# A change to a kernel

A Trainium2 kernel in raw Bass. Each change is traced through the code before it is run; then its result is given, and at the end why.

## The inputs

The reference program's inputs, by name, type and shape:

~~~text
L0_attn_a_x: float32 [16, 256, 128]
L0_attn_a_W_qkv: float32 [128, 6144]
L0_attn_a_W_out: float32 [1024, 128]
L0_attn_b_w_kv_down: float32 [128, 128]
L0_attn_b_w_kv_up: float32 [128, 2048]
L0_attn_b_w_q: float32 [128, 1024]
L0_attn_b_w_out: float32 [1024, 128]
L0_ffn_Wg: float32 [128, 8]
L0_ffn_bg: float32 [8]
L0_ffn_W1: float32 [8, 128, 256]
L0_ffn_b1: float32 [8, 256]
L0_ffn_W2: float32 [8, 256, 128]
L0_ffn_b2: float32 [8, 128]
L0_ffn_gamma: float32 [128]
L0_ffn_beta: float32 [128]
L1_attn_a_Wq: float32 [128, 128]
L1_attn_a_bq: float32 [128]
L1_attn_a_Wk: float32 [128, 128]
L1_attn_a_bk: float32 [128]
L1_attn_a_Wv: float32 [128, 128]
L1_attn_a_bv: float32 [128]
L1_attn_a_Wo: float32 [128, 128]
L1_attn_a_bo: float32 [128]
L1_attn_a_Whel: float32 [16, 64, 8]
L1_attn_a_bhel: float32 [16, 64]
L1_attn_b_Wv: float32 [128, 128]
L1_attn_b_Wo: float32 [128, 128]
L1_attn_b_Wg: float32 [16, 128]
L1_attn_b_Wb: float32 [16, 128]
L1_ffn_gate_w: float32 [8, 128]
L1_ffn_shared_gate: float32 [256, 128]
L1_ffn_shared_up: float32 [256, 128]
L1_ffn_shared_down: float32 [128, 256]
L1_ffn_r_gate: float32 [8, 256, 128]
L1_ffn_r_up: float32 [8, 256, 128]
L1_ffn_r_down: float32 [8, 128, 256]
~~~

## The kernel

This version passes the check below. Parts that the changes do not touch are left out, as marked.

~~~python
from contextlib import ExitStack
import concourse.bass as bass
from concourse import mybir
F32 = mybir.dt.float32
BF16 = mybir.dt.bfloat16
I32 = mybir.dt.int32
ACT = mybir.ActivationFunctionType
ALU = mybir.AluOpType
AX = mybir.AxisListType
P = 128
BATCH = 16
SEQ = 256
TOK = BATCH * SEQ
TILES = TOK // P
HEADS = 16
PAIRS = HEADS // 2
STEPS = PAIRS * BATCH
TRI = 3 * P
EXPERTS = 8
# ... lines 20 to 22 left out
def reached(eng, sem, count):
    if not isinstance(count, int) or count > 0:
        eng.wait_ge(sem, count)
def skewed(eng, steps, lag, body, unroll=2):
# ... lines 27 to 41 left out
def live(n, steps):
    return not isinstance(n, int) or 0 <= n < steps
def turns(eng, count):
    yield 0
    with eng.Fori(1, count) as i:
        yield i
# ... lines 48 to 50 left out
    def sb(self, name, shape, dt=F32):
        return self.ctx.enter_context(self.nc.sbuf_tensor(f"{self.name}_{name}", shape, dt))
    def bank(self, name, shape=(P, 512), dt=F32):
        return self.ctx.enter_context(self.nc.psum_tensor(f"{self.name}_{name}", list(shape), dt))
    def sem(self, name):
        s = self.nc.alloc_semaphore(f"{self.name}_{name}")
        self.sems.append(s)
        return s
# ... lines 59 to 67 left out
        def sb(name, shape, dt=F32):
            return ctx.enter_context(nc.sbuf_tensor(name, shape, dt))
        self.X = sb("X", [P, TILES, P])
        self.XN = sb("XN", [P, TILES, P])
        self.XNT = sb("XNT", [P, TOK])
        self.ident = sb("ident", [P, P])
# ... lines 74 to 79 left out
        def sb(name, shape, dt=F32):
            return ctx.enter_context(nc.sbuf_tensor(name, shape, dt))
# ... lines 82 to 84 left out
        self.before = sb("rt_before", [P, P])
# ... lines 86 to 96 left out
        loaded, zeroed, made = ph.sem("loaded"), ph.sem("zeroed"), ph.sem("made")
        filled, same_ok, spread, cut = (ph.sem(x) for x in ("filled", "same_ok", "spread", "cut"))
        with nc.Block() as block:
            @block.sync
            def _(sp):
                sp.dma_start(sh.X[:], x.rearrange("b (h p) c -> p (b h) c", p=P)).then_inc(loaded, 16)
                sp.wait_ge(loaded, 16)
# ... lines 104 to 140 left out
            def _(dve):
                dve.wait_ge(made, 3)
                nc.vector.tensor_reduce(rt.same[:], sh.ident[:].rearrange("p (t e) -> p e t", e=EXPERTS), AX.X,
                                        ALU.add).then_inc(same_ok, 1)
                dve.wait_ge(same_ok, 1)
                for c in range(2):
                    nc.vector.tensor_copy(rt.earlier[:, c, :].rearrange("p (t e) -> p t e", e=EXPERTS),
                                          rt.same[:].unsqueeze(1).broadcast_to([P, TILES, EXPERTS])).then_inc(spread, 1)
# ... lines 149 to 178 left out
        turned = ph.bank("turned", (P, 4, 512))
        stats, chain, sqrt_in, sqrt_done = ph.sem("stats"), ph.sem("chain"), ph.sem("sqrt_in"), ph.sem("sqrt_done")
        normed, turn, evac = ph.sem("normed"), ph.sem("turn"), ph.sem("evac")
        with nc.Block() as block:
            @block.vector
            def _(dve):
                tile_statistics(nc, dve, st, sh.X, stats)
                row_statistics(nc, dve, st, mean, rstd, work, chain, sqrt_in, sqrt_done)
                for g in range(G):
                    for t in range(4 * g, 4 * g + 4):
                        ins = nc.vector.tensor_scalar(sh.XN[:, t, :], sh.X[:, t, :], mean[:, t:t + 1], rstd[:, t:t + 1],
                                                      ALU.subtract, ALU.mult)
                    ins.then_inc(normed, 1)
            @block.scalar
            def _(act):
                act.wait_ge(sqrt_in, 1)
                nc.scalar.activation(work[:, 6, :], work[:, 5, :], ACT.Sqrt).then_inc(sqrt_done, 1)
                for g in range(G):
                    act.wait_ge(turn, g + 1)
                    nc.scalar.activation(sh.XNT[:, g * 512:(g + 1) * 512], turned[:, g % 4, :], ACT.Copy).then_inc(evac, 1)
            @block.tensor
            def _(pe):
                for g in range(G):
                    pe.wait_ge(normed, g + 1)
                    reached(pe, evac, g - 3)
                    for i in range(4):
                        ins = nc.tensor.transpose(turned[:, g % 4, i * P:(i + 1) * P], sh.XN[:, 4 * g + i, :], sh.ident[:])
                    ins.then_inc(turn, 1)
def lookahead_attention(nc, sh, rt, empty, W_qkv, W_out):
    D = 64
    SCALE = D ** -0.5
# ... lines 210 to 220 left out
        gated, minus = ph.sb("gated", [P, 2, TRI]), ph.sb("minus", [P, 2, TRI])
# ... lines 222 to 228 left out
        projected, kept = ph.sem("projected"), ph.sem("kept")
        look_mm, term_mm, score_mm, su_mm, turned, out_mm, y_mm = (
            ph.sem(x) for x in ("look_mm", "term_mm", "score_mm", "su_mm", "turned", "out_mm", "y_mm"))
        th_look_ok, th_su_ok, exp_ok, heads_ok = (ph.sem(x) for x in ("th_look_ok", "th_su_ok", "exp_ok", "heads_ok"))
        look_ok, term_ok, gated_ok, minus_ok, inv_ok, prob_ok, probT_ok, added = (
            ph.sem(x) for x in ("look_ok", "term_ok", "gated_ok", "minus_ok", "inv_ok", "prob_ok", "probT_ok", "added"))
# ... lines 235 to 330 left out
                def turn(n, h):
                    pe.wait_ge(prob_ok, 2 * n + h + 1)
                    if not isinstance(n, int) or n + 1 < STEPS:
                        pe.wait_ge(term_ok, 2 * (n + 1) + h + 1)
                    for b in range(3):
                        ins = nc.tensor.transpose(term_turn[:, h, b * P:(b + 1) * P], prob[:, h, b * P:(b + 1) * P],
                                                  sh.ident[:])
                    ins.then_inc(turned, 1)
# ... lines 339 to 495 left out
def latent_attention(nc, sh, hw, w_down, w_up, w_q, w_out):
    SCALE = 64 ** -0.5
    HD = HEADS * 64
    CHUNKS = TOK // 512
# ... lines 500 to 510 left out
        proj, ps_score, ps_turn = (ph.bank(x, (P, 2, 512)) for x in ("proj", "ps_score", "ps_turn"))
# ... lines 512 to 587 left out
                def turn(n, h):
                    pe.wait_ge(prob_ok, 2 * n + h + 1)
                    reached(pe, probT_ok, 2 * n + h - 1)
                    for b in range(3):
                        ins = nc.tensor.transpose(ps_turn[:, h, b * P:(b + 1) * P], prob[:, h, b * P:(b + 1) * P],
                                                  sh.ident[:])
                    ins.then_inc(turned, 1)
# ... lines 595 to 709 left out
def top2_mixture(nc, sh, rt, slots, name, Wg, bg, W1, b1, W2, b2, gamma, beta):
    E, F = EXPERTS, 256
    CHUNKS = TOK // 512
    ROUTED = rt.tiles2
    PARTS = ((0, 4), (4, 20), (20, ROUTED))
    with Phase(nc, name) as ph:
# ... lines 716 to 723 left out
        gateT = ph.sb("gateT", [E, TOK])
        amount = ph.sb("amount", [P, 2, P])
        padded = ph.sb("padded", [P, E], I32)
        prod = ph.sb("prod", [P, E, E])
        ends, base = ph.sb("ends", [P, E]), ph.sb("base", [P, E])
        place, slot = ph.sb("place", [P, 2, TILES]), ph.sb("slot", [P, 2, TILES], U32)
# ... lines 730 to 755 left out
        with nc.Block() as block:
# ... lines 757 to 913 left out
            def _(dve):
                wide = [P, TILES, E]
                count = [0]
# ... lines 917 to 1011 left out
            def _(act):
                act.wait_ge(sqrt_in, 1)
                nc.scalar.activation(work[:, 6, :], work[:, 5, :], ACT.Sqrt).then_inc(sqrt_done, 1)
def routed_mixture(nc, sh, ew, rt, slots, name, gate_w):
    E, F = EXPERTS, 256
    CHUNKS = TOK // 512
    ROUTED = rt.tiles
    PARTS = ((0, 4), (4, 16), (16, ROUTED))
    with Phase(nc, name) as ph:
# ... lines 1021 to 1025 left out
        prod = ph.sb("prod", [P, E, E])
        ends, base = ph.sb("ends", [P, E]), ph.sb("base", [P, E])
        place = ph.sb("place", [P, TILES])
        slot = ph.sb("slot", [P, TILES], U32)
# ... lines 1030 to 1035 left out
        th, gu, hid = ph.sb("th", [P, 2, 512]), ph.sb("gu", [P, 2, 512]), ph.sb("hid", [P, 2, 2, 512])
# ... lines 1037 to 1042 left out
        (home_ok, x_mm, x_ok, both_mm, rth_ok, rgu_ok, rhid_ok, h_mm, h_ok, y_mm, y_ok, summed) = (
            ph.sem(x) for x in ("home_ok", "x_mm", "x_ok", "both_mm", "rth_ok", "rgu_ok", "rhid_ok", "h_mm", "h_ok",
                                "y_mm", "y_ok", "summed"))
# ... lines 1046 to 1051 left out
        with nc.Block() as block:
# ... lines 1053 to 1203 left out
            def _(dve):
                wide = [P, TILES, E]
                count = [0]
# ... lines 1207 to 1260 left out
                def gated(j):
# ... lines 1262 to 1286 left out
        def sb(name):
            return ctx.enter_context(nc.sbuf_tensor(name, [P, 18, P], F32))
        self.gate, self.up, self.down = sb("gateT"), sb("upT"), sb("downT")
def load_experts(nc, sh, ew, shared_gate, shared_up, shared_down, r_gate, r_up, r_down):
    with Phase(nc, "ew") as ph:
        raw = ph.sb("raw", [P, 3, 18, P])
        bank = ph.bank("bank", (P, 2, 512))
        turned, kept = ph.sem("turned"), ph.sem("kept")
# ... lines 1295 to 1307 left out
            def _(pe):
                for n, (_, m, i) in enumerate(groups):
                    pe.wait_ge(loaded[m], 32)
                    reached(pe, kept, n - 1)
                    for b in range(3):
                        ins = nc.tensor.transpose(bank[:, n % 2, b * P:(b + 1) * P], raw[:, m, i + b, :], sh.ident[:])
                    ins.then_inc(turned, 1)
            @block.scalar
            def _(act):
                for n, (dst, m, i) in enumerate(groups):
                    act.wait_ge(turned, n + 1)
                    nc.scalar.activation(dst[:, i:i + 3, :].rearrange("p b c -> p (b c)"), bank[:, n % 2, 0:3 * P],
                                         ACT.Copy).then_inc(kept, 1)
                act.wait_ge(kept, len(groups))
class HelicalWeights:
    LOADS = 8 + 4 * HEADS
    def __init__(self, nc, ctx, Wq, bq, Wk, bk, Wv, bv, Wo, bo, Whel, bhel):
        def sb(name, shape):
            return ctx.enter_context(nc.sbuf_tensor(f"hw_{name}", shape, F32))
# ... lines 1327 to 1333 left out
    def clear(self, nc, pool, zeroed, picked):
# ... lines 1335 to 1337 left out
        for z in range(2):
            for c1 in range(2):
                for j in range(2):
                    view = self.pick[:, z, c1, 64 * j:64 * j + 64].rearrange("p (u c d) -> p u c d", c=2, d=8)[:, :, c1, :]
                    nc.gpsimd.affine_select(out=view, in_=view, compare_op=ALU.not_equal, fill=1.0,
                                            base=-16 * z - 8 * j, pattern=[[-32, 4], [-1, 8]],
                                            channel_multiplier=1).then_inc(picked, 1)
# ... lines 1345 to 1361 left out
def helical_attention(nc, sh, hw):
    HD, HX = 8, 64
    TURNS = STEPS // 2
    UNITS = 4
    HALF = SEQ // 2
    DOT = (HX // 2) / HD ** 0.5
    SCALE = 0.5 / (HX // 2)
    LIFT = 1024.0
    with Phase(nc, "la") as ph:
# ... lines 1371 to 1377 left out
        with Phase(nc, "ls") as ps:
# ... lines 1379 to 1381 left out
            turned, kept, q_mm, q_ok, s_mm, s_ok, v_mm, v_ok = (ps.sem(x) for x in (
                "turned", "kept", "q_mm", "q_ok", "s_mm", "s_ok", "v_mm", "v_ok"))
            CH = TOK // 512
            with nc.Block() as block:
                blocks = [raw[:, i, :] for i in range(4)] + [hel[:, half, c, :] for half in range(2) for c in range(2)]
                @block.tensor
                def _(pe):
                    def turn(g):
                        reached(pe, kept, g - 1)
                        for i in range(4):
                            ins = nc.tensor.transpose(bank[:, g % 2, i * P:(i + 1) * P], blocks[4 * g + i], sh.ident[:])
                        ins.then_inc(turned, 1)
# ... lines 1394 to 1410 left out
                    for side in range(2):
                        pairs = qk[:, side, :].rearrange("p (b s c) -> p b s c", b=BATCH, c=2)
# ... lines 1413 to 1423 left out
                def _(act):
# ... lines 1425 to 1432 left out
                    for n in range(16):
                        act.wait_ge(s_mm, n + 1)
                        side, half, g = n // 8, n // 4 % 2, n % 4
# ... lines 1436 to 1444 left out
                def _(dve):
                    for c in range(CH):
                        dve.wait_ge(v_mm, c + 1)
                        nc.vector.tensor_tensor(v[:, 4 * c:4 * c + 4, :],
                                                bank[:, c % 2, :].rearrange("p (t c) -> p t c", t=4),
                                                bvb[:].unsqueeze(1).broadcast_to([P, 4, P]), ALU.add).then_inc(v_ok, 1)
        with Phase(nc, "lm") as ps:
            KINDS = 4
            GROUP = 4
# ... lines 1454 to 1458 left out
            unit = ps.sb("unit", [P, 2, 2, 2, 2, HALF])
# ... lines 1460 to 1465 left out
            ps_hel, ps_turn = (ps.bank(x, (P, 2, 512)) for x in ("ps_hel", "ps_turn"))
# ... lines 1467 to 1477 left out
            def move_out(eng, g, i, sem):
# ... lines 1479 to 1481 left out
                to = (heads, totals)[side][head * HD:(head + 1) * HD, bass.ds(g * GROUP * SEQ, GROUP * SEQ)]
# ... lines 1483 to 1491 left out
            with nc.Block() as block:
                @block.sync
                def _(sp):
# ... lines 1495 to 1501 left out
                    def stage(m, b, z):
# ... lines 1503 to 1505 left out
                    def turn(g, i):
# ... lines 1507 to 1523 left out
                def _(pool):
                    def values(o, k):
# ... lines 1526 to 1550 left out
                def _(pe):
# ... lines 1552 to 1580 left out
                    def turn(o, u):
# ... lines 1582 to 1624 left out
                def _(act):
# ... lines 1626 to 1645 left out
                    def keep_out(w, k):
                        act.wait_ge(out_mm, w + 1)
                        to = out_cols(k, w // 4, 1)
# ... lines 1649 to 1716 left out
        with Phase(nc, "lo") as ps:
            CH = TOK // 512
            logs = ps.sb("logs", [P, 2, 512])
            bank = ps.bank("bank", (P, 2, 512))
            log_ok, inv_ok, normed, y_mm, shifted, added, moved, moved_too = (ps.sem(x) for x in (
                "log_ok", "inv_ok", "normed", "y_mm", "shifted", "added", "moved", "moved_too"))
            with nc.Block() as block:
                @block.sync
                def _(sp):
                    for i in range(MOVES - 1, MOVES // 2 - 1, -1):
                        move_out(sp, GROUPS - 1, i, moved)
                @block.gpsimd
                def _(pool):
                    for c in range(CH):
                        x = sh.X[:, 4 * c:4 * c + 4, :]
                        nc.gpsimd.tensor_tensor(x, x, bob[:].unsqueeze(1).broadcast_to([P, 4, P]), ALU.add
                                                ).then_inc(shifted, 1)
                @block.scalar
                def _(act):
                    for i in range(MOVES // 2):
                        move_out(act, GROUPS - 1, i, moved_too)
                    for c in range(CH):
# ... lines 1739 to 1744 left out
                        nc.scalar.activation(totals[:, cols], logs[:, c % 2, :], ACT.Exp, scale=-1.0).then_inc(inv_ok, 1)
                @block.vector
                def _(dve):
                    for c in range(CH + 1):
# ... lines 1749 to 1755 left out
                        if c > 0:
                            dve.wait_ge(y_mm, c)
                            dve.wait_ge(shifted, c)
                            x = sh.X[:, 4 * c - 4:4 * c, :]
                            nc.vector.tensor_tensor(x, x, bank[:, (c - 1) % 2, :].rearrange("p (t c) -> p t c", t=4), ALU.add
                                                    ).then_inc(added, 1)
                @block.tensor
                def _(pe):
                    for c in range(CH):
# ... lines 1765 to 1769 left out
                        ins.then_inc(y_mm, 1)
def token_projection(nc, sh, name, src, w, bias):
    CH = TOK // 512
    with Phase(nc, name) as ps:
        bank, ps_y = ps.bank("bank", (P, 2, 512)), ps.bank("ps_y", (P, 2, 512))
        srcT = ps.sb("srcT", [P, 2, 512])
        turned, kept, y_mm, biased, added = (ps.sem(x) for x in ("turned", "kept", "y_mm", "biased", "added"))
        with nc.Block() as block:
            @block.tensor
            def _(pe):
                for c in range(CH):
                    reached(pe, kept, c - 1)
                    for i in range(4):
                        ins = nc.tensor.transpose(bank[:, c % 2, i * P:(i + 1) * P], src[:, 4 * c + i, :], sh.ident[:])
                    ins.then_inc(turned, 1)
                    pe.wait_ge(kept, c + 1)
                    reached(pe, added, c - 1)
# ... lines 1787 to 1789 left out
                    ins.then_inc(y_mm, 1)
            @block.scalar
            def _(act):
                for c in range(CH):
                    act.wait_ge(turned, c + 1)
                    reached(act, y_mm, c - 1)
                    nc.scalar.activation(srcT[:, c % 2, :], bank[:, c % 2, :], ACT.Copy).then_inc(kept, 1)
            @block.gpsimd
            def _(pool):
                for c in range(CH):
                    x = sh.X[:, 4 * c:4 * c + 4, :]
                    nc.gpsimd.tensor_tensor(x, x, bias[:].unsqueeze(1).broadcast_to([P, 4, P]), ALU.add).then_inc(biased, 1)
            @block.vector
            def _(dve):
                for c in range(CH):
                    dve.wait_ge(y_mm, c + 1)
                    dve.wait_ge(biased, c + 1)
                    x = sh.X[:, 4 * c:4 * c + 4, :]
                    nc.vector.tensor_tensor(x, x, ps_y[:, c % 2, :].rearrange("p (t c) -> p t c", t=4),
                                            ALU.add).then_inc(added, 1)
# ... lines 1810 to 1826 stand in the diff
            wT = ps.sb("wT", [P, 3, P])
            n2 = ps.sb("n2", [P, TILES, HEADS])
            norm, inv = ps.sb("norm", [P, TILES, HEADS]), ps.sb("inv", [P, TILES, HEADS])
            th = ps.sb("th", [P, 2, 512])
            bank = ps.bank("bank", (P, 2, 512))
            (loaded, turned, kept, chain, sq_ok, sqrt_in, sqrt_ok, unit_ok, zeroed, spread_ok, p_mm, p_ok, th_ok, half_ok, r_mm,
             r_ok) = (ps.sem(x) for x in (
                 "loaded", "turned", "kept", "chain", "sq_ok", "sqrt_in", "sqrt_ok", "unit_ok", "zeroed", "spread_ok", "p_mm",
                 "p_ok", "th_ok", "half_ok", "r_mm", "r_ok"))
            sq = rT[:].rearrange("p (t c) -> p t c", t=TILES)
            with nc.Block() as block:
                @block.sync
                def _(sp):
                    for i, m in enumerate((Wv, Wo)):
                        sp.dma_start(raw[:, i, :], m).then_inc(loaded, 16)
                    with nc.allow_non_contiguous_dma("two gates of two thousand weights"):
                        for i, m in enumerate((Wb, Wg)):
# ... lines 1844 to 1856 stand in the diff
                    for i in range(2):
                        ins = nc.tensor.transpose(bank[:, 0, i * P:(i + 1) * P], raw[:, i, :], sh.ident[:])
                    ins.then_inc(turned, 1)
                    pe.wait_ge(kept, 4)
                    for n in range(3 * CH):
                        if 2 <= n <= CH + 1:
                            pe.wait_ge(p_ok, n - 1)
                        elif n > CH + 1:
                            pe.wait_ge(th_ok, n - 1 - CH)
                            pe.wait_ge(p_ok, CH)
                        nc.tensor.matmul(bank[:, n % 2, :], wT[:, n // CH, :], sh.XNT[:, (n % CH) * 512:(n % CH + 1) * 512],
                                         start=True, stop=True).then_inc(p_mm, 1)
                    pe.wait_ge(th_ok, 2 * CH)
                    for c in range(CH):
                        pe.wait_ge(unit_ok, c + 1)
                        reached(pe, r_ok, c - 1)
                        for i in range(4):
                            ins = nc.tensor.transpose(bank[:, c % 2, i * P:(i + 1) * P], sh.XN[:, 4 * c + i, :], sh.ident[:])
                        ins.then_inc(r_mm, 1)
                @block.scalar
                def _(act):
                    nc.scalar.activation(sq, sh.XN[:], ACT.Square).then_inc(sq_ok, 1)
                    act.wait_ge(turned, 1)
                    nc.scalar.activation(wT[:, 0, :], bank[:, 0, 0:P], ACT.Copy).then_inc(kept, 1)
                    nc.scalar.activation(woT[:], bank[:, 0, P:2 * P], ACT.Copy).then_inc(kept, 1)
                    act.wait_ge(loaded, 64)
                    for i in range(2):
                        nc.scalar.activation(wT[:, 1 + i, :].rearrange("p (h d) -> p h d", d=HD),
                                             small[:, i, :].unsqueeze(2).broadcast_to([P, HEADS, HD]),
                                             ACT.Copy).then_inc(kept, 1)
                    for n in range(3 * CH):
                        act.wait_ge(p_mm, n + 1)
                        at = slice((n % CH) * 512, (n % CH + 1) * 512)
                        if n < CH:
                            nc.scalar.activation(vT[:, at], bank[:, n % 2, :], ACT.Copy).then_inc(p_ok, 1)
                        else:
                            reached(act, half_ok, n - CH - 1)
                            nc.scalar.activation(th[:, n % 2, :], bank[:, n % 2, :], ACT.Tanh, scale=0.5).then_inc(th_ok, 1)
                    act.wait_ge(sqrt_in, 1)
                    nc.scalar.activation(norm[:].rearrange("p t h -> p (t h)"), n2[:].rearrange("p t h -> p (t h)"),
                                         ACT.Sqrt).then_inc(sqrt_ok, 1)
                    for c in range(CH):
                        act.wait_ge(r_mm, c + 1)
                        nc.scalar.activation(rT[:, c * 512:(c + 1) * 512], bank[:, c % 2, :], ACT.Copy).then_inc(r_ok, 1)
                @block.vector
                def _(dve):
                    heads = sh.XN[:].rearrange("p t (h d) -> p t h d", d=HD)
                    nc.vector.memset(vT[:, TOK:TOK + SLOT], 0.0)
                    dve.wait_ge(sq_ok, 1)
                    nc.vector.tensor_reduce(n2[:], sq.rearrange("p t (h d) -> p t h d", d=HD), AX.X,
                                            ALU.add).then_inc(chain, 1)
                    dve.wait_ge(chain, 1)
# ... lines 1909 to 1916 stand in the diff
                    dve.wait_ge(chain, 2)
                    for c in range(CH):
                        t = slice(4 * c, 4 * c + 4)
# ... lines 1920 to 2113 stand in the diff
                        nc.vector.tensor_tensor(x, x, bank[:, c % 2, :].rearrange("p (t c) -> p t c", t=4),
                                                ALU.add).then_inc(added, 1)
def store(nc, sh, out):
    with Phase(nc, "st") as ph:
        stored = ph.sem("stored")
        with nc.Block() as block:
            @block.sync
            def _(sp):
                sp.dma_start(out.rearrange("b (h p) c -> p (b h) c", p=P), sh.X[:]).then_inc(stored, 16)
                sp.wait_ge(stored, 16)
def hybrid_kernel(nc, a, out):
    def args(prefix, names):
        return [a[f"{prefix}_{n}"] for n in names.split()]
    with ExitStack() as ctx:
        sh = Shared(nc, ctx)
# ... lines 2129 to 2168 left out
~~~

## The check

Each version is built for the chip and then run in the instruction-level simulator with its race detector on. The run must end, and the outputs must be finite and agree with the reference within bounds. A version can fail by a data race, a semaphore race, a deadlock, NaN or inf, wrong values, a read of memory that it has not written, or a refusal by the build. The simulator fills memory that was never written with NaN and refuses most reads of bytes that still belong to an earlier tile.

## Change 1, to the kernel above

~~~diff
--- before.py
+++ after.py
@@ -1810,17 +1810,21 @@
 def delta_attention(nc, sh, Wv, Wo, Wg, Wb):
     HD = P // HEADS
     SLOT = 8
-    HALF = SEQ // 2
-    SLOTS = HALF // SLOT
+    STEP = 4
+    PAIRED = STEP * (STEP - 1) // 2
+    BLOCKS = SEQ // STEP
+    QUARTERS = 4
+    RUN = BLOCKS // QUARTERS
+    CHUNK = 8
+    CHUNKS = BLOCKS // CHUNK
+    WIDE = BATCH * HD
     CH = TOK // 512
     with Phase(nc, "da") as ph:
-        betaT, gateT = (ph.sb(x, [P, TOK]) for x in ("betaT", "gateT"))
-        vT = ph.sb("vT", [P, TOK + SLOT])
-        S = ph.sb("S", [P, 3, HD, BATCH])
-        out = sh.XNT[:].rearrange("p (b t) -> p b t", b=BATCH)
+        betaT, vT = (ph.sb(x, [P, TOK + SLOT]) for x in ("betaT", "vT"))
+        gateT = ph.sb("gateT", [P, TOK])
         rT = ph.sb("rT", [P, TOK])
         woT = ph.sb("woT", [P, P])
-        spread = ph.sb("spread", [P, HD, P])
+        head_sum = ph.sb("head_sum", [P, P])
         with Phase(nc, "ds") as ps:
             raw = ps.sb("raw", [P, 2, P])
             small = ps.sb("small", [P, 2, HEADS])
@@ -1844,13 +1848,13 @@
                             sp.dma_start(small[:, i, :], m.rearrange("h c -> c h")).then_inc(loaded, 16)
                 @block.gpsimd
                 def _(pool):
-                    nc.gpsimd.memset(spread[:], 0.0).then_inc(zeroed, 1)
+                    nc.gpsimd.memset(head_sum[:], 1.0).then_inc(zeroed, 1)
                     pool.wait_ge(zeroed, 1)
-                    for k in range(HD):
-                        nc.gpsimd.tensor_copy(
-                            spread[:, k, :].rearrange("p (h d) -> p h d", d=HD),
-                            sh.ident[:].rearrange("p (h d) -> p h d", d=HD)[:, :, k:k + 1].broadcast_to([P, HEADS, HD])
-                        ).then_inc(spread_ok, 1)
+                    for n, (step, base) in enumerate(((-HD, 0), (HD, HD - 1))):
+                        nc.gpsimd.affine_select(out=head_sum[:], in_=head_sum[:], compare_op=ALU.is_ge, fill=0.0, base=base,
+                                                pattern=[[step, HEADS], [0, HD]], channel_multiplier=1 if step < 0 else -1
+                                                ).then_inc(spread_ok, 1)
+                        pool.wait_ge(spread_ok, n + 1)
                 @block.tensor
                 def _(pe):
                     pe.wait_ge(loaded, 64)
@@ -1909,8 +1913,8 @@
                     nc.vector.tensor_scalar(n2[:], n2[:], 1e-24, None, ALU.max).then_inc(sqrt_in, 1)
                     for n in range(2 * CH):
                         dve.wait_ge(th_ok, n + 1)
-                        dst = (betaT, gateT)[n // CH]
-                        nc.vector.tensor_scalar(dst[:, (n % CH) * 512:(n % CH + 1) * 512], th[:, n % 2, :], 0.5, 0.5,
+                        dst, sign = ((betaT, -0.5), (gateT, 0.5))[n // CH]
+                        nc.vector.tensor_scalar(dst[:, (n % CH) * 512:(n % CH + 1) * 512], th[:, n % 2, :], sign, sign,
                                                 ALU.mult, ALU.add).then_inc(half_ok, 1)
                     dve.wait_ge(sqrt_ok, 1)
                     nc.vector.reciprocal(inv[:], norm[:]).then_inc(chain, 1)
@@ -1920,194 +1924,194 @@
                         nc.vector.tensor_tensor(heads[:, t], heads[:, t], inv[:, t, :].unsqueeze(3)
                                                 .broadcast_to([P, 4, HEADS, HD]), ALU.mult).then_inc(unit_ok, 1)
                     dve.wait_ge(half_ok, CH)
-                    b, r = (x[:].rearrange("p (b t) -> p b t", b=BATCH) for x in (betaT, rT))
-                    nc.vector.memset(b[:, :, 0:1], 0.0)
+                    starts = betaT[:, 0:TOK].rearrange("p (b t) -> p b t", b=BATCH)
+                    nc.vector.memset(starts[:, :, 0:1], 0.0)
+                    nc.vector.memset(betaT[:, TOK:TOK + SLOT], 0.0)
                     for c in range(CH):
                         dve.wait_ge(r_ok, c + 1)
-                        two = slice(2 * c, 2 * c + 2)
-                        nc.vector.tensor_tensor(b[:, two, 1:SEQ], b[:, two, 1:SEQ], r[:, two, 0:SEQ - 1], ALU.mult)
+                        nc.vector.tensor_tensor(betaT[:, 512 * c + 1:512 * c + 513], betaT[:, 512 * c + 1:512 * c + 513],
+                                                rT[:, 512 * c:512 * c + 512], ALU.mult)
         with Phase(nc, "dr") as ps:
-            RW = ps.sb("RW", [P, 2, HD, 2, BATCH, 2, SLOT])
-            prod = sh.XN[:].rearrange("p t c -> p (t c)")[:, 0:3 * (HD + 1) * BATCH * SLOT].rearrange(
-                "p (z k b t) -> p z k b t", z=3, k=HD + 1, b=BATCH)
-            E = ps.sb("E", [P, 2, 3, BATCH, SLOT])
-            away = ps.sb("away", [P, 3, HD, BATCH])
-            unit = ps.sb("unit", [P, HD])
-            bank = ps.bank("bank", (P, HD, 512))
-            r_mm, r_ok, fill_ok, away_ok, s_ok, prod_ok, o_ok, out_ok, z_ok, unit_ok = (ps.sem(x) for x in (
-                "r_mm", "r_ok", "fill_ok", "away_ok", "s_ok", "prod_ok", "o_ok", "out_ok", "z_ok", "unit_ok"))
-            r, wb = (t[:].rearrange("p (b g t) -> p b g t", b=BATCH, g=2) for t in (rT, betaT))
-            v_next = vT[:, 1:TOK + 1].rearrange("p (b g t) -> p b g t", b=BATCH, g=2)
-            out_halves = sh.XNT[:].rearrange("p (b g t) -> p b g t", b=BATCH, g=2)
-            RUNS = (slice(0, 1), slice(1, 3))
+            by_block = [t.rearrange("p (b n i) -> p b n i", b=BATCH, i=STEP) for t in (
+                rT[:], betaT[:, 1:TOK + 1], vT[:, 1:TOK + 1], sh.XN[:].rearrange("p t c -> p (t c)"))]
+            keys, writes, v_next, values = by_block
+            pair_rest = ps.sb("pair_rest", [P, 2 * RUN * BATCH * PAIRED])
+            pair_first = sh.XNT[:, 0:2 * RUN * BATCH * PAIRED]
+            pair_cols = RUN * BATCH * PAIRED
+            prod, away = ps.sb("prod", [P, STEP, WIDE]), ps.sb("away", [P, STEP, WIDE])
+            picked = ps.sb("picked", [P, HD])
+            vhat = ps.sb("vhat", [P, 4, STEP, BATCH, HD])
+            errs = ps.sb("errs", [P, 2, HD, BATCH, CHUNK * STEP])
+            out = sh.XNT[:].rearrange("p (c b t) -> p c b t", c=CHUNKS, b=BATCH)
+            part_k, part_v = (ps.sb(x, [P, BATCH, RUN, STEP - 1]) for x in ("part_k", "part_v"))
+            state = ps.bank("state")
+            err = ps.bank("err", (P, 2, 2, 512))
+            pair_ps = ps.bank("pair_ps", (P, 3, 512))
+            (ready, pairs_ok, pair_mm, pair_kept, k_ok, v_copied, v_ok, vhat_ok, v_mm, prod_ok, err_mm, away_ok, state_mm,
+             kept, whole) = (ps.sem(x) for x in (
+                 "ready", "pairs_ok", "pair_mm", "pair_kept", "k_ok", "v_copied", "v_ok", "vhat_ok", "v_mm", "prod_ok",
+                 "err_mm", "away_ok", "state_mm", "kept", "whole"))
+            moved = [ps.sem(f"moved{i}") for i in range(2)]
+            def pairs(q):
+                t, at = (pair_first, q) if q < 2 else (pair_rest[:], q - 2)
+                return t[:, at * pair_cols:(at + 1) * pair_cols]
+            FIRST = (0, 3, 5)
+            def later(q, j):
+                lo = FIRST[j]
+                return pairs(q).rearrange("p (b n s) -> p b n s", b=BATCH, s=PAIRED)[:, :, :, lo:lo + STEP - 1 - j]
+            def quarter(x, q):
+                return x[:, :, RUN * q:RUN * (q + 1), :]
+            def spread_over(x, q, j):
+                return quarter(x, q)[:, :, :, j:j + 1].broadcast_to([P, BATCH, RUN, STEP - 1 - j])
+            def solve_step(eng, x, part, q, j, half):
+                rest = part[:, :, :, 0:STEP - 1 - j]
+                if half == 0:
+                    return eng.tensor_tensor(rest, later(q, j), spread_over(x, q, j), ALU.mult)
+                to = quarter(x, q)[:, :, :, j + 1:STEP]
+                return eng.tensor_tensor(to, to, rest, ALU.add)
             with nc.Block() as block:
                 @block.tensor
                 def _(pe):
-                    for c in turns(pe, SLOTS):
-                        for k in range(HD):
-                            reached(pe, r_ok, HD * (c - 1) + k + 1)
-                            for i, src in enumerate((r, wb)):
-                                ins = nc.tensor.matmul(bank[:, k, i * 256:(i + 1) * 256], spread[:, k, :],
-                                                       src[:, :, :, bass.ds(c * SLOT, SLOT)], start=True, stop=True)
-                            ins.then_inc(r_mm, 1)
+                    def inject(n, half):
+                        pe.wait_ge(vhat_ok, n + 1)
+                        reached(pe, kept, 2 * (n - 2) + half + 1)
+                        nc.tensor.matmul(err[:, n % 2, half, 0:2 * WIDE], head_sum[:],
+                                         vhat[:, n % 4, 2 * half:2 * half + 2].rearrange("p i b d -> p (i b d)"),
+                                         start=True, stop=False).then_inc(v_mm, 1)
+                    for q in range(QUARTERS):
+                        pe.wait_ge(pairs_ok, 3 * (q + 1))
+                        reached(pe, pair_kept, q)
+                        for c in range(3):
+                            ins = nc.tensor.matmul(pair_ps[:, c, :], head_sum[:], pairs(q)[:, c * 512:(c + 1) * 512],
+                                                   start=True, stop=True)
+                        ins.then_inc(pair_mm, 1)
+                    pe.wait_ge(ready, 2)
+                    nc.tensor.matmul(state[:, 0:WIDE], sh.ident[:], prod[:, 0, :], start=True, stop=True).then_inc(state_mm, 1)
+                    inject(0, 0)
+                    inject(0, 1)
+                    for n in range(BLOCKS):
+                        for i in range(STEP):
+                            pe.wait_ge(prod_ok, STEP * n + i + 1)
+                            ins = nc.tensor.matmul(err[:, n % 2, i // 2, i % 2 * WIDE:(i % 2 + 1) * WIDE], head_sum[:],
+                                                   prod[:, i, :], start=False, stop=True)
+                            if i % 2 == 1:
+                                ins.then_inc(err_mm, 1)
+                        if n + 1 < BLOCKS:
+                            inject(n + 1, 0)
+                        for i in range(STEP):
+                            pe.wait_ge(away_ok, STEP * n + i + 1)
+                            ins = nc.tensor.matmul(state[:, 0:WIDE], sh.ident[:], away[:, i, :], start=False, stop=True)
+                        ins.then_inc(state_mm, 1)
+                        if n + 1 < BLOCKS:
+                            inject(n + 1, 1)
+                @block.vector
+                def _(dve):
+                    nc.vector.memset(prod[:], 0.0).then_inc(ready, 1)
+                    nc.vector.tensor_reduce(picked[:], sh.ident[:].rearrange("p (h k) -> p k h", k=HD), AX.X, ALU.add,
+                                            negate=True).then_inc(ready, 1)
+                    for q in range(QUARTERS):
+                        for j in range(STEP - 1):
+                            nc.vector.tensor_tensor(later(q, j), quarter(keys, q)[:, :, :, j + 1:STEP],
+                                                    spread_over(writes, q, j), ALU.mult).then_inc(pairs_ok, 1)
+                    for q in range(QUARTERS):
+                        dve.wait_ge(pair_kept, q + 1)
+                        for j in range(STEP - 1):
+                            for half in range(2):
+                                done = 2 * ((STEP - 1) * q + j) + half
+                                reached(dve, k_ok, done)
+                                solve_step(nc.vector, keys, part_k, q, j, half).then_inc(k_ok, 1)
+                    dve.wait_ge(k_ok, 2 * (STEP - 1) * QUARTERS)
+                    def along(x, n, i):
+                        return x[:, :, n, i:i + 1].broadcast_to([P, BATCH, HD])
+                    def wide(x):
+                        return x.rearrange("p (b d) -> p b d", d=HD)
+                    for n in range(BLOCKS):
+                        dve.wait_ge(state_mm, n + 1)
+                        for i in range(STEP):
+                            nc.vector.tensor_tensor(wide(prod[:, i, :]), along(keys, n, i), wide(state[:, 0:WIDE]),
+                                                    ALU.mult).then_inc(prod_ok, 1)
+                        for i in range(STEP):
+                            dve.wait_ge(err_mm, 2 * n + i // 2 + 1)
+                            nc.vector.tensor_tensor(wide(away[:, i, :]), along(writes, n, i),
+                                                    wide(err[:, n % 2, i // 2, i % 2 * WIDE:(i % 2 + 1) * WIDE]),
+                                                    ALU.mult).then_inc(away_ok, 1)
                 @block.scalar
                 def _(act):
-                    def keep_unit_run(c, half):
-                        act.wait_ge(o_ok, 2 + 2 * SLOT * (c + 1))
-                        nc.scalar.activation(r[:, :, 0, bass.ds(c * SLOT, SLOT)], E[:, half, 2], ACT.Copy).then_inc(z_ok, 1)
-                    def slot(c, half):
-                        if live(c - 2, SLOTS):
-                            keep_unit_run(c - 2, half)
-                        for k in range(HD):
-                            act.wait_ge(r_mm, HD * c + k + 1)
-                            nc.scalar.activation(RW[:, half, k].rearrange("p i b g t -> p (i b g t)"), bank[:, k, :],
-                                                 ACT.Copy).then_inc(r_ok, 1)
-                        for q in range(2):
-                            if not isinstance(c, int) or c > 0:
-                                act.wait_ge(o_ok, 2 + 2 * SLOT * (c - 1) + SLOT * q + SLOT)
-                            at = slice(q * SLOT // 2, (q + 1) * SLOT // 2)
-                            nc.scalar.activation(
-                                prod[:, 0:2, HD, :, at],
-                                v_next[:, :, :, bass.ds(c * SLOT + q * SLOT // 2, SLOT // 2)].rearrange("p b g t -> p g b t"),
-                                ACT.Copy, scale=-1.0).then_inc(fill_ok, 1)
-                    slot(0, 0)
-                    slot(1, 1)
-                    with act.Fori(1, SLOTS // 2) as m:
-                        slot(2 * m, 0)
-                        slot(2 * m + 1, 1)
-                    keep_unit_run(SLOTS - 2, 0)
-                    keep_unit_run(SLOTS - 1, 1)
+                    nc.scalar.activation(sh.XN[:].rearrange("p t c -> p (t c)"), vT[:, 1:TOK + 1], ACT.Copy).then_inc(v_copied, 1)
+                    for q in range(QUARTERS):
+                        act.wait_ge(pair_mm, q + 1)
+                        nc.scalar.activation(pairs(q), pair_ps[:].rearrange("p c n -> p (c n)"), ACT.Copy).then_inc(pair_kept, 1)
+                    for n in range(BLOCKS):
+                        c, m = n // CHUNK, n % CHUNK
+                        if m == 0 and c >= 2:
+                            act.wait_ge(moved[c % 2], 16 * HD * (c // 2))
+                        for half in range(2):
+                            act.wait_ge(away_ok, STEP * n + 2 * half + 2)
+                            t = STEP * m + 2 * half
+                            nc.scalar.activation(errs[:, c % 2].rearrange("p d b t -> p t b d")[:, t:t + 2],
+                                                 err[:, n % 2, half, 0:2 * WIDE].rearrange("p (i b d) -> p i b d", i=2, d=HD),
+                                                 ACT.Copy).then_inc(kept, 1)
+                @block.sync
+                def _(sp):
+                    for c in range(CHUNKS):
+                        sp.wait_ge(kept, 2 * CHUNK * (c + 1))
+                        if c == 0:
+                            sp.wait_ge(v_ok, 2 * (STEP - 1) * 2)
+                        for d in range(HD):
+                            sp.dma_start(out.rearrange("(h k) c b t -> k h c (b t)", k=HD)[d][:, c, :],
+                                         errs[:].rearrange("(h k) z d b t -> k h z d (b t)", k=HD)[d][:, c % 2, d, :]
+                                         ).then_inc(moved[c % 2], 16)
                 @block.gpsimd
                 def _(pool):
-                    def keep_outputs(c, half):
-                        pool.wait_ge(o_ok, 2 + 2 * SLOT * (c + 1))
-                        nc.gpsimd.tensor_tensor(out_halves[:, :, :, bass.ds(c * SLOT, SLOT)],
-                                                E[:, half, 0:2].rearrange("p g b t -> p b g t"),
-                                                v_next[:, :, :, bass.ds(c * SLOT, SLOT)], ALU.add).then_inc(out_ok, 1)
-                    with pool.Fori(0, SLOTS // 2) as m:
-                        keep_outputs(2 * m, 0)
-                        keep_outputs(2 * m + 1, 1)
-                @block.vector
-                def _(dve):
-                    def step(c, half, j):
-                        t = c * SLOT + j
-                        before = E[:, half, :, :, j - 1] if j else E[:, 1 - half, :, :, SLOT - 1]
-                        for stage in range(4):
-                            for i, run in enumerate(RUNS):
-                                count = 2 * t + i + 1
-                                wide = [P, i + 1, HD, BATCH]
-                                if stage == 0:
-                                    dve.wait_ge(o_ok, count)
-                                    nc.vector.tensor_tensor(away[:, run], RW[:, half, :, 1, :, i, j].unsqueeze(1).broadcast_to(wide),
-                                                            before[:, run].unsqueeze(2).broadcast_to(wide),
-                                                            ALU.mult).then_inc(away_ok, 1)
-                                elif stage == 1:
-                                    dve.wait_ge(away_ok, count)
-                                    nc.vector.tensor_tensor(S[:, run], S[:, run], away[:, run], ALU.subtract).then_inc(s_ok, 1)
-                                elif stage == 2:
-                                    dve.wait_ge(s_ok, count + 2)
-                                    nc.vector.tensor_tensor(prod[:, run, 0:HD, :, j],
-                                                            RW[:, half, :, 0, :, i, j].unsqueeze(1).broadcast_to(wide),
-                                                            S[:, run], ALU.mult).then_inc(prod_ok, 1)
-                                else:
-                                    dve.wait_ge(prod_ok, count)
-                                    if j % (SLOT // 2) == 0 and i == 0:
-                                        dve.wait_ge(fill_ok, 2 * c + 2 * j // SLOT + 1)
-                                    nc.vector.tensor_reduce(E[:, half, run, :, j],
-                                                            prod[:, run, :, :, j].rearrange("p z k b -> p z b k"),
-                                                            AX.X, ALU.add).then_inc(o_ok, 1)
-                    nc.vector.tensor_reduce(unit[:], sh.ident[:].rearrange("p (h k) -> p k h", k=HD), AX.X, ALU.add
-                                            ).then_inc(unit_ok, 1)
-                    nc.vector.memset(prod[:, 2, HD, :, :], 0.0)
-                    nc.vector.memset(S[:, 0:2], 0.0).then_inc(s_ok, 1)
-                    dve.wait_ge(unit_ok, 1)
-                    nc.vector.tensor_copy(S[:, 2], unit[:].unsqueeze(2).broadcast_to([P, HD, BATCH])).then_inc(s_ok, 1)
-                    nc.vector.memset(E[:, 1, 0, :, SLOT - 1:SLOT], 0.0)
-                    nc.vector.tensor_scalar(E[:, 1, 1, :, SLOT - 1:SLOT], v_next[:, :, 0, HALF - 1:HALF], -1.0, None, ALU.mult
-                                            ).then_inc(o_ok, 1)
-                    nc.vector.tensor_copy(E[:, 1, 2, :, SLOT - 1:SLOT], r[:, :, 0, HALF - 1:HALF]).then_inc(o_ok, 1)
-                    dve.wait_ge(s_ok, 2)
-                    dve.wait_ge(o_ok, 2)
-                    for m in turns(dve, SLOTS // 2):
-                        for half in range(2):
-                            c = 2 * m + half
-                            dve.wait_ge(r_ok, HD * (c + 1))
-                            reached(dve, out_ok, c - 1)
-                            reached(dve, z_ok, c - 1)
-                            for j in range(SLOT):
-                                step(c, half, j)
+                    gates = gateT[:].rearrange("p (b c t) -> p c b t", b=BATCH, c=CHUNKS)
+                    v_chunks = vT[:, 1:TOK + 1].rearrange("p (b c t) -> p c b t", b=BATCH, c=CHUNKS)
+                    def solve(q, k):
+                        reached(pool, v_ok, 2 * (STEP - 1) * q + k)
+                        solve_step(nc.gpsimd, values, part_v, q, k // 2, k % 2).then_inc(v_ok, 1)
+                    def lift(n):
+                        reached(pool, v_mm, 2 * (n - 3))
+                        nc.gpsimd.tensor_tensor(
+                            vhat[:, n % 4],
+                            values[:, :, n, :].rearrange("p b i -> p i b").unsqueeze(3).broadcast_to([P, STEP, BATCH, HD]),
+                            picked[:].unsqueeze(1).unsqueeze(1).broadcast_to([P, STEP, BATCH, HD]), ALU.mult).then_inc(vhat_ok, 1)
+                    def finish_chunk(c):
+                        pool.wait_ge(moved[c % 2], 16 * HD * (c // 2 + 1))
+                        nc.gpsimd.tensor_tensor(out[:, c], out[:, c], v_chunks[:, c], ALU.add).then_inc(whole, 1)
+                        pool.wait_ge(whole, 2 * c + 1)
+                        nc.gpsimd.tensor_tensor(gates[:, c], gates[:, c], out[:, c], ALU.mult).then_inc(whole, 1)
+                    pool.wait_ge(ready, 2)
+                    pool.wait_ge(v_copied, 1)
+                    for k in range(6):
+                        if k == 0:
+                            pool.wait_ge(pair_kept, 1)
+                        solve(0, k)
+                    for n in range(BLOCKS):
+                        q, m = n // RUN, n % RUN
+                        if m == 0:
+                            pool.wait_ge(v_ok, 6 * (q + 1))
+                        lift(n)
+                        if q + 1 < QUARTERS and 2 <= m < 8:
+                            if m == 2:
+                                pool.wait_ge(pair_kept, q + 2)
+                            solve(q + 1, m - 2)
+                        if m % CHUNK == CHUNK - 1 and n >= 2 * CHUNK - 1:
+                            finish_chunk(n // CHUNK - 1)
+                    finish_chunk(CHUNKS - 1)
         with Phase(nc, "do") as ps:
-            FOUR = 4
-            mask = ps.sb("mask", [P, P])
-            square = ps.sb("square", [P, 2, FOUR, P])
-            turned = ps.sb("turned", [P, 2, FOUR, P])
-            bank, ps_turn, ps_more = (ps.bank(x, (P, 2, 512)) for x in ("bank", "ps_turn", "ps_more"))
-            masked, squared, turn_mm, kept, more_mm, whole, gated, y_mm, added = (ps.sem(x) for x in (
-                "masked", "squared", "turn_mm", "kept", "more_mm", "whole", "gated", "y_mm", "added"))
-            unit_run = rT[:].rearrange("p (b g t) -> p b g t", b=BATCH, g=2)
-            QUADS = BATCH // FOUR
+            bank = ps.bank("bank", (P, 2, 512))
+            y_mm, added = (ps.sem(x) for x in ("y_mm", "added"))
             with nc.Block() as block:
-                @block.gpsimd
-                def _(pool):
-                    g = gateT[:].rearrange("p (b t) -> p b t", b=BATCH)
-                    for c in range(CH):
-                        o = out[:, 2 * c:2 * c + 2, :]
-                        pool.wait_ge(whole, c // 2 + 1)
-                        nc.gpsimd.tensor_tensor(g[:, 2 * c:2 * c + 2, :], g[:, 2 * c:2 * c + 2, :], o,
-                                                ALU.mult).then_inc(gated, 1)
                 @block.tensor
                 def _(pe):
-                    def turn(q):
-                        pe.wait_ge(squared, q + 1)
-                        reached(pe, kept, q - 1)
-                        for i in range(FOUR):
-                            ins = nc.tensor.transpose(ps_turn[:, q % 2, i * P:(i + 1) * P], square[:, q % 2, i, :], sh.ident[:])
-                        ins.then_inc(turn_mm, 1)
-                    def more(q):
-                        pe.wait_ge(kept, q + 1)
-                        reached(pe, whole, q - 1)
-                        for i in range(FOUR):
-                            ins = nc.tensor.matmul(ps_more[:, q % 2, i * P:(i + 1) * P], turned[:, q % 2, i, :],
-                                                   unit_run[:, FOUR * q + i, 0, :], start=True, stop=True)
-                        ins.then_inc(more_mm, 1)
-                    for q in range(QUADS + 1):
-                        if q < QUADS:
-                            turn(q)
-                        if q > 0:
-                            more(q - 1)
                     for c in range(CH):
-                        pe.wait_ge(gated, c + 1)
                         reached(pe, added, c - 1)
                         for i in range(4):
                             t = 4 * c + i
                             ins = nc.tensor.matmul(bank[:, c % 2, i * P:(i + 1) * P], gateT[:, t * P:(t + 1) * P], woT[:],
                                                    start=True, stop=True)
                         ins.then_inc(y_mm, 1)
-                @block.scalar
-                def _(act):
-                    for q in range(QUADS):
-                        act.wait_ge(turn_mm, q + 1)
-                        reached(act, more_mm, q - 1)
-                        nc.scalar.activation(turned[:, q % 2].rearrange("p i c -> p (i c)"), ps_turn[:, q % 2, :], ACT.Copy
-                                             ).then_inc(kept, 1)
                 @block.vector
                 def _(dve):
-                    nc.vector.tensor_reduce(mask[:], spread[:].rearrange("p k c -> p c k"), AX.X, ALU.add).then_inc(masked, 1)
-                    dve.wait_ge(masked, 1)
-                    for q in range(QUADS + 1):
-                        if q < QUADS:
-                            reached(dve, turn_mm, q - 1)
-                            wide = [P, FOUR, HEADS, HD]
-                            nc.vector.tensor_tensor(
-                                square[:, q % 2].rearrange("p i (h k) -> p i h k", k=HD),
-                                mask[:].rearrange("p (h k) -> p h k", k=HD).unsqueeze(1).broadcast_to(wide),
-                                S[:, 0, :, FOUR * q:FOUR * q + FOUR].rearrange("p k b -> p b k").unsqueeze(2).broadcast_to(wide),
-                                ALU.mult).then_inc(squared, 1)
-                        if q > 0:
-                            dve.wait_ge(more_mm, q)
-                            o = out[:, FOUR * (q - 1):FOUR * q, HALF:SEQ]
-                            nc.vector.tensor_tensor(o, o, ps_more[:, (q - 1) % 2, :].rearrange("p (i t) -> p i t", i=FOUR), ALU.add
-                                                    ).then_inc(whole, 1)
                     for c in range(CH):
                         dve.wait_ge(y_mm, c + 1)
                         x = sh.X[:, 4 * c:4 * c + 4, :]
~~~

### Trace

1. Hunks in order.
 - Constants: STEP=4, PAIRED=6, BLOCKS=64, QUARTERS=4, RUN=16, CHUNK=8, CHUNKS=8, WIDE=128. `betaT` gains a tail of 8 columns; `S` and `spread` go; `head_sum` [P, P] comes.
 - Pool in "ds": eight copies into `spread` become a memset and two `affine_select` on `head_sum`, with `zeroed` and `spread_ok`.
 - DVE in "ds": `betaT` gets factors -0.5, -0.5.
 - DVE, end of "ds": two memsets on `betaT`, then eight products, each 512 columns wide and shifted by one.
 - "dr" is rewritten: `state` (1 bank), `err` (4), `pair_ps` (3), new buffers, fifteen semaphores plus two `moved`, and DMAs on sync.
 - "do" loses its mask, square and transpose work and the `gated` wait.

2. `head_sum`: the memset is followed by `pool.wait_ge(zeroed, 1)`, and each select by `spread_ok` n+1. Condition 0 is p - 8h >= 0; condition 1 is 8h + 7 - p >= 0. What remains is a block of ones per head. The pattern has 16 x 8 = 128 entries for a 128-column row. The count agrees; whether the builder wants the output view split likewise is not shown.

3. End of "ds" on DVE. The lines are `dve.wait_ge(half_ok, CH)`, `nc.vector.memset(starts[:, :, 0:1], 0.0)`, `nc.vector.memset(betaT[:, TOK:TOK + SLOT], 0.0)`, `dve.wait_ge(r_ok, c + 1)`, then the product on `betaT[:, 512 * c + 1:512 * c + 513]`. The first memset writes columns 0, 256, 512, ..., 3840.
 Trip c=0 reads and writes 1..512, which includes 256 and 512. Trip c=3 covers 1537..2048, including 1792 and 2048. Trip c=7 covers 3585..4096, including 3840 and the tail column 4096 from the second memset. The removed product covered only 1:SEQ of each sequence, so it never touched a memset column. This dependency is new.

4. Question: does some wait order the memsets before the products? Neither memset has a `then_inc`. The only wait between is `r_ok`, raised by ACT after `r_mm`; PE raises `r_mm` after `unit_ok` c+1, which DVE raised before the memsets. So `r_ok` can stand at 8 without either memset being complete, and no path leads from the memsets to the products. `half_ok` at CH covers the sigmoid writes only.
 The Trainium skill's VectorE page says the drain does not make a read after write on the same engine safe, and asks for a semaphore; it also records that one intervening DVE operation removed the stale reads measured. The tail memset intervenes for c=0, so silicon may well read right, but that is a measurement and not an ordering the detector can follow. The printed code waits at every other such place: `dve.wait_ge(chain, 1)`, `reached(dve, k_ok, done)`, `pool.wait_ge(whole, 2 * c + 1)`. This access stays unordered.

5. Pair sums. `pair_cols` = 16*16*6 = 1536, three banks. PE waits `pairs_ok` 3(q+1) and `pair_kept` q before reusing `pair_ps`; ACT writes back after `pair_mm` q+1, when PE has read `pairs(q)`. The DVE solve waits `pair_kept` q+1 and each previous `k_ok`. Pool waits `pair_kept` 1 for quarter 0 and q+2 at m=2 for the following ones. `values` is written by ACT under `v_copied`, which pool waits for. Closed.

6. State and error banks. Initially PE waits `ready` 2, writes zeros into `state` with start=True, and `state_mm` becomes 1. Block n ends with `state_mm` n+2; DVE at n waits n+1. At n=0 that is 1, at n=30 it is 31, at n=63 it is 64. PE writes `state` after `away_ok` 4n+1, which DVE raises after its prod reads of the bank. The first matmul of each `err` bank is an inject with start=True over columns 0..255, then two start=False writes; each half has its own bank, so no clear hits another group.
 ACT reads half h after `away_ok` 4n+2h+2, when DVE has read both columns of that bank. `inject(n+1, h)` waits `kept` 2(n-1)+h+1, which is that half of block n-1. No two engines use a bank unordered.

7. `prod` and `away`: DVE overwrites at n after `state_mm` n+1, which follows PE's reads for n-1; matmuls complete in program order. `vhat`: `lift(n)` waits `v_mm` 2(n-3), both injects of n-4; n=4 waits 2, n=63 waits 120. Closed.

8. `errs` and `moved`. Eight DMAs of 16 raise 128 per chunk. ACT at chunk 2 waits `moved[0]` 128, at chunk 7 waits `moved[1]` 384. Chunk c+2's DMAs need `kept` from an ACT that already saw chunk c complete, so partial counts cannot mix. Pool's `finish_chunk(7)` waits 512, the total.

9. `XNT` reuse: `pair_first` covers columns 0..3071 and chunk DMAs write 512c onwards. Readers after ACT's write-back are the DVE solve, finished before block 0, and pool's solves of quarters 0 and 1, which is `v_ok` 12; `sp.wait_ge(v_ok, 2 * (STEP - 1) * 2)` is 12. That suspected overwrite closes.

10. Deadlock: pool at n=15 has lifted 0..15 and waits for chunk 0, needing only blocks 0..7; at n=63 it waits for chunk 6, blocks up to 55. PE's first inject needs `vhat_ok` 1 after `pair_kept` 1. No cycle.

11. Values and space. Forward elimination with `keys` and `values` matches err_i = k_i S - v_i + sum A_ij err_j, with negative `writes`; `picked` is negated, and adding `v_chunks` restores the output. Phase memory grows by about 20 KiB; the scope of other residents is left out, so no total forms. In "do", `gateT` is complete by the previous phase, and PE reads it in the following block.

12. Forecast: the only fault found is step 4, present on every schedule in "ds", before the "dr" work starts. If the detector orders same-engine Vector accesses by queue, the version should pass; the code's own same-engine waits argue against this. A data race is the likelier result.

Verdict before the run: it fails with a data race (chance of passing: 33 in 100).

### Result

The version was refused by the build.

~~~text
AssertionError: Cannot rearrange SBTensorHandle or PSumTensorHandle across different partitions
  line 2171, in kernel: hybrid_kernel(nc, args, out)
  line 2155, in hybrid_kernel: delta_attention(nc, sh, *args("L1_attn_b", "Wv Wo Wg Wb"))
  line 2054, in delta_attention: @block.sync
  line 2061, in _: sp.dma_start(out.rearrange("(h k) c b t -> k h c (b t)", k=HD)[d][:, c, :],
~~~

## Why change 1 failed

Another version passed the same check. Against the failing version:

~~~diff
--- before.py
+++ after.py
@@ -1925,8 +1925,9 @@
                                                 .broadcast_to([P, 4, HEADS, HD]), ALU.mult).then_inc(unit_ok, 1)
                     dve.wait_ge(half_ok, CH)
                     starts = betaT[:, 0:TOK].rearrange("p (b t) -> p b t", b=BATCH)
-                    nc.vector.memset(starts[:, :, 0:1], 0.0)
-                    nc.vector.memset(betaT[:, TOK:TOK + SLOT], 0.0)
+                    nc.vector.memset(starts[:, :, 0:1], 0.0).then_inc(half_ok, 1)
+                    nc.vector.memset(betaT[:, TOK:TOK + SLOT], 0.0).then_inc(half_ok, 1)
+                    dve.wait_ge(half_ok, 2 * CH + 2)
                     for c in range(CH):
                         dve.wait_ge(r_ok, c + 1)
                         nc.vector.tensor_tensor(betaT[:, 512 * c + 1:512 * c + 513], betaT[:, 512 * c + 1:512 * c + 513],
@@ -1993,14 +1994,15 @@
                         for i in range(STEP):
                             pe.wait_ge(prod_ok, STEP * n + i + 1)
                             ins = nc.tensor.matmul(err[:, n % 2, i // 2, i % 2 * WIDE:(i % 2 + 1) * WIDE], head_sum[:],
-                                                   prod[:, i, :], start=False, stop=True)
+                                                   prod[:, i, :], start=False, stop=i % 2 == 1)
                             if i % 2 == 1:
                                 ins.then_inc(err_mm, 1)
                         if n + 1 < BLOCKS:
                             inject(n + 1, 0)
                         for i in range(STEP):
                             pe.wait_ge(away_ok, STEP * n + i + 1)
-                            ins = nc.tensor.matmul(state[:, 0:WIDE], sh.ident[:], away[:, i, :], start=False, stop=True)
+                            ins = nc.tensor.matmul(state[:, 0:WIDE], sh.ident[:], away[:, i, :], start=False, stop=True,
+                                                   skip_group_check=True)
                         ins.then_inc(state_mm, 1)
                         if n + 1 < BLOCKS:
                             inject(n + 1, 1)
@@ -2058,9 +2060,7 @@
                         if c == 0:
                             sp.wait_ge(v_ok, 2 * (STEP - 1) * 2)
                         for d in range(HD):
-                            sp.dma_start(out.rearrange("(h k) c b t -> k h c (b t)", k=HD)[d][:, c, :],
-                                         errs[:].rearrange("(h k) z d b t -> k h z d (b t)", k=HD)[d][:, c % 2, d, :]
-                                         ).then_inc(moved[c % 2], 16)
+                            sp.dma_start(out[d::HD, c], errs[d::HD, c % 2, d]).then_inc(moved[c % 2], 16)
                 @block.gpsimd
                 def _(pool):
                     gates = gateT[:].rearrange("p (b c t) -> p c b t", b=BATCH, c=CHUNKS)
~~~

The refusal comes from the DMA loop that the change adds on the sync queue. The message's frame stops at `out.rearrange("(h k) c b t -> k h c (b t)", k=HD)[d][:, c, :]`. `out` is a view of `sh.XNT`, and its first dim is the 128 partitions. The pattern splits that dim into `(h k)` with k = 8 and puts `k` first, so `h`, a step of 8 partitions, becomes a later dim. The builder's assertion, "Cannot rearrange SBTensorHandle or PSumTensorHandle across different partitions", rejects the rearrange itself; the later `[d]`, which would leave one partition dim again, does not help. The source view `errs[:].rearrange("(h k) z d b t -> k h z d (b t)", k=HD)` has the same form. The deciding rule comes from the message.

The repair's third hunk removes both: `out[d::HD, c]` and `errs[d::HD, c % 2, d]` select the same partitions d, d+8, ..., sixteen of them, by a stepped slice of dim 0. The same data moves, so the refused expression is gone rather than hidden.

The other two hunks concern other matters. The first adds a wait for the memsets on `betaT`; the second changes `stop` and adds `skip_group_check=True`. No run shows what the failing version would have met there, since the build ended first: not run.

On a chip. The build refuses this version, so no program exists and nothing reaches a chip.

The trace in hindsight. Step 8 missed the fault, though its counts hold. It took the eight DMAs only as a count, "Eight DMAs of 16 raise 128 per chunk", and assumed their operands were legal; no step looked at `"(h k) c b t -> k h c (b t)"`. `out` is built from `sh.XNT[:]`, an SBUF tensor whose dim 0 is partitions, and the pattern splits exactly that dim. Other SBUF views printed keep `p` whole and first; where partitions are chosen, as in `[head * HD:(head + 1) * HD, ...]`, it is a slice of dim 0. The Trainium skill's DMA page warns against SBUF views whose non-leading dim steps partitions.

Step 4 named the memsets without increments. The repair adds `half_ok` increments and `dve.wait_ge(half_ok, 2 * CH + 2)` there, so the passing version lacks that gap; whether the detector would have reported it is not run. Step 12 ranked it first although a refusal by the build precedes any race.

Step 6 said nothing of the `stop` flags, which the repair also changes.

To carry over. When a change adds a DMA on a view of a raw SBUF tensor (an `SBTensorHandle`), read the rearrange pattern for the partition dim: splitting dim 0 and moving part of it is refused by this builder even if a later index would leave one partition dim, while a stepped slice of dim 0 built.
